# A change to a kernel

A Trainium2 kernel in raw Bass. Each change is traced through the code before it is run; then its result is given, and at the end why.

## The inputs

From the reference program:

~~~python
kernel_name = 'mk_decoder_postln_d1_seqx_r4_aee5e3'
~~~

The reference program's inputs, by name, type and shape:

~~~text
x: float32 [8, 256, 256]
ctx_1024: float32 [8, 256, 256]
L0_attn_A_log: float32 [256, 16]
L0_attn_W_B: float32 [16, 256]
L0_attn_W_C: float32 [256, 16]
L0_attn_D_skip: float32 [256]
L0_attn_log_dt: float32 [256]
L0_attn_W_in: float32 [512, 256]
L0_attn_b_in: float32 [512]
L0_attn_W_out: float32 [256, 256]
L0_attn_b_out: float32 [256]
L0_attn_ln_g: float32 [256]
L0_attn_ln_b: float32 [256]
L0_xattn_igate_w: float32 [8, 768]
L0_xattn_igate_b: float32 [8]
L0_xattn_fgate_w: float32 [8, 768]
L0_xattn_fgate_b: float32 [8]
L0_xattn_norm_w: float32 [256]
L0_ffn_gate_w: float32 [6, 256]
L0_ffn_gate_b: float32 [6]
L0_ffn_ew1: float32 [6, 256, 256]
L0_ffn_ew2: float32 [6, 256, 256]
L0_ffn_ew3: float32 [6, 256, 256]
L0_ffn_fc1: float32 [256, 256]
L0_ffn_fc2: float32 [256, 256]
L0_ffn_fc3: float32 [256, 256]
~~~

## The kernel

This version passes the check below. Parts that the changes do not touch are left out, as marked.

~~~python
import math
import concourse.bass as bass
from concourse import mybir
F32 = mybir.dt.float32
F32R = mybir.dt.float32r
BF16 = mybir.dt.bfloat16
I32 = mybir.dt.int32
ALU = mybir.AluOpType
ACT = mybir.ActivationFunctionType
X = mybir.AxisListType.X
P = 128
B, S, D = 8, 256, 256
T = B * S // P
KC = D // P
NG = 4
GT = T // NG
GN = GT * P
NS = 16
NH, DH = 8, 32
HG = P // DH
DV = DH + 1
NE = 6
# ... lines 23 to 26 left out
C_LOGDT, C_DSKIP, C_BIN, C_LNG, C_LNB, C_ALOG, C_GB = 0, 2, 4, 8, 10, 12, 44
N_COLS = 46
def build(nc, x, ctx, ctx_t, cols, rows, win_t, wb_t, wc_t, wout_t, gates_t, moe_w, router_t, out):
    class Region:
        def __init__(self, start):
            self.at = start
        def __call__(self, name, shape, dt=F32):
            size = int(np_prod(shape[1:])) * (2 if dt == BF16 else 4)
            t = nc.alloc_sbuf_tensor_at(name, shape, dt, offset=self.at)
            self.at += (size + 31) // 32 * 32
            return t
# ... lines 38 to 42 left out
    keep = Region((nc.sbuf_base + 31) // 32 * 32)
    x_tm = keep("x_tm", [P, T, D])
    x1 = keep("x1", [P, T, D])
    xq_t = keep("xq_t", [P, KC, B * S])
    acc = keep("acc", [P, T, D])
    z_t = acc[:, :, :].rearrange("p t d -> p (t d)").rearrange("p (c n) -> p c n", c=KC)
    split_at = keep.at
# ... lines 50 to 56 left out
    onehot_f = keep("onehot_f", [2 * NH, NH, P])
    onehot = keep("onehot", [2 * NH, NH, P], F32R)
    inv_d = keep("inv_d", [P, P])
    ones = keep("ones", [P, S])
    pow_e = keep("pow_e", [P, 16])
# ... lines 62 to 67 stand in the diff
    gw = keep("gw", [P, 3 * KC, 2 * NH])
    gw_ctx = keep("gw_ctx", [P, KC, 2 * NH])
    stats = keep("stats", [P, T, 6])
    mv = keep("mv", [P, T, 2])
    rstd = keep("rstd", [P, T])
    small = keep("small", [P, T, 2 * NH])
    tok = keep("tok", [P, 4, B * NH])
    wr = keep("wr", [P, KC, NE])
    wrh = keep("wrh", [P, KC, NE], F32R)
    wrl = keep("wrl", [P, KC, NE], F32R)
    raw = keep("raw", [P, 3, KC, D])
    expert0_at = keep.at
    wh0 = keep("wh0", [P, 3, KC, D], F32R)
    wl0 = keep("wl0", [P, 3, KC, D], F32R)
    shared_at = keep.at
    ra = Region(shared_at)
    decay_pow = ra("decay_pow", [P, KC, NS, S])
    xm_t = ra("xm_t", [NS, B * S])
    cx_t = ra("cx_t", [P, KC, B * S])
    win = ra("win", [P, KC, 2 * D])
# ... lines 88 to 96 stand in the diff
    rs = Region(ra_top)
    wout = rs("wout", [P, KC, D])
    woh = rs("woh", [P, KC, D], F32R)
    wol = rs("wol", [P, KC, D], F32R)
    tsteps_i = rs("tsteps_i", [P, S], I32)
    tsteps = rs("tsteps", [P, S])
    dt = rs("dt", [P, KC])
    dt_mean = rs("dt_mean", [P, 1])
    log_a = rs("log_a", [P, KC, NS])
    b_in2 = rs("b_in2", [P, 4])
# ... lines 107 to 112 left out
    rb = Region(shared_at)
    kbd = [rb(f"kbd{i}", [P, KC, HG, S]) for i in range(2)]
    ctb = [rb(f"ctb{i}", [P, 2, D]) for i in range(2)]
# ... lines 116 to 135 left out
    rr_ = Region(split_at)
    gsel = rr_("gsel", [P, 2, 2, 2, B, NH])
    fa = rr_("fa", [P, S])
    fe = rr_("fe", [P, S])
    fl = rr_("fl", [P, S])
    fm = rr_("fm", [P, S])
    ls = rr_("ls", [P, S])
    fcum = rr_("fcum", [P, S])
    g = rr_("g", [P, S])
    mx = rr_("mx", [P, S])
    nmx = rr_("nmx", [P, S])
    mld = rr_("mld", [P, S])
    em = rr_("em", [P, S])
    e1 = rr_("e1", [P, P])
# ... lines 150 to 155 stand in the diff
    sil = re_("sil", [P, KC, GN])
    hbuf = re_("hbuf", [P, KC, GN])
    hh = [re_(f"hh{i}", [P, KC, GN], F32R) for i in range(2)]
    hl = [re_(f"hl{i}", [P, KC, GN], F32R) for i in range(2)]
    wh, wl = [wh0, wh1], [wl0, wl1]
    lg = re_("lg", [P, T, NE])
    pe_ = re_("pe_", [P, T, NE])
    pr = re_("pr", [P, T, NE])
    eq = re_("eq", [P, T, NE])
    kk = re_("kk", [P, T, NE])
    oh1 = re_("oh1", [P, T, NE])
    p1 = re_("p1", [P, T, NE])
    oh2 = re_("oh2", [P, T, NE])
    ge = re_("ge", [P, T, NE])
    lgt = re_("lgt", [NE, B * S])
    m1 = re_("m1", [P, T])
    m2 = re_("m2", [P, T])
    km = re_("km", [P, T])
    rw = re_("rw", [P, T])
    assert max(rs.at, rb.at, re_.at) <= nc.sbuf_usable_end, (rs.at, rb.at, re_.at)
    ps = nc.alloc_psum_tensor("ps", [P, 8, 512], F32)
# ... lines 177 to 179 left out
    def sem(name):
        assert name not in names
        names[name] = nc.alloc_semaphore(name)
        return names[name]
    def wait(eng, s, n):
        if not isinstance(n, int) or n > 0:
            eng.wait_ge(s, n)
# ... lines 187 to 192 stand in the diff
    s_mirror, s_mir, s_mirc = sem("mirror_made"), sem("bproj_mirrored"), sem("bproj_mirror_copied")
    s_tstep_i, s_edt, s_ea = (
        sem(n) for n in ("tstep_i", "exp_log_dt", "exp_a_log"))
    s_decay_step = sem("decay_step")
    s_dmul, s_dexp, s_amean, s_am_sb, s_am_t, s_amt_sb, s_pad, s_toep = (
        sem(n) for n in ("decay_scaled", "decay_exp", "decay_summed", "decay_mean_copied", "decay_mean_t",
                         "decay_mean_t_copied", "decay_stored", "toeplitz_loaded"))
    s_dtm, s_bias, s_bin2, s_winf, s_wih, s_wil, s_woh, s_wol, s_gwc = (
        sem(n) for n in ("dt_mean_copied", "bias_summed", "bias_made", "win_scaled", "win_hi", "win_lo", "wout_hi",
                         "wout_lo", "gate_ctx_weights"))
    lns = [{k: sem(f"{k}_{i}") for k in ("stats", "aggr", "vareps", "rstd", "normed", "turned", "hi", "lo")}
           for i in range(2)]
    s_proj, s_projc, s_x2b, s_bp, s_bps, s_conv, s_xm, s_xmt, s_xmtc = (
        sem(n) for n in ("projected", "projected_copied", "x2b_made", "bproj_summed", "bproj_scaled", "conv_done",
                         "conv_copied", "conv_t", "conv_t_copied"))
    s_wcd, s_u, s_y, s_yh, s_yl, s_o, s_r, s_st1, s_ag1, s_ve1, s_rs1, s_x1, s_x1t, s_q, s_g = (
        sem(n) for n in ("mixed", "skip_added", "gated", "gated_hi", "gated_lo", "out_projected", "residual1",
                         "stats_r1", "aggr_r1", "vareps_r1", "rstd_r1", "x1_made", "x1_turned", "q_copied",
                         "gates_summed"))
    s_gc, s_gs, s_gt, s_fa, s_fe, s_fl, s_em, s_e1, s_wx, s_gh, s_gl, s_tt, s_tok, s_gmd = (
        sem(n) for n in ("gates_copied", "gates_ordered", "gates_turned", "f_abs", "f_exp", "f_ln", "exp_neg_max",
                         "carry_weight", "key_weight", "gm_hi", "gm_lo", "rows_turned", "rows_copied", "gm_stored"))
    s_row_step = sem("row_step")
    s_kz, s_vone = sem("kbd_cleared"), sem("value_ones")
    s_in = [sem(f"batch_loaded{i}") for i in range(2)]
    (s_vs, s_vm, s_vb, s_wv, s_free, s_sc, s_dec, s_c, s_st, s_sbd, s_int, s_car, s_n0, s_n1, s_sq, s_ss, s_nrm,
     s_nre, s_rec, s_rec2, s_var, s_vare, s_rsd, s_rr, s_hn, s_hw, s_r2) = (
        sem(n) for n in ("v_summed", "v_mean", "v_centred", "v_weighted", "batch_freed", "scores_ready", "decay_done",
# ... lines 221 to 224 left out
    s_nr0 = sem("norm_positive")
    s_raw, s_wh, s_wl, s_wr2, s_ab, s_sil, s_h, s_hh, s_hl, s_yr, s_acc = (
        sem(n) for n in ("raw_loaded", "expert_hi", "expert_lo", "router_split", "up_ready", "silu_done",
                         "hidden_done", "hidden_hi", "hidden_lo", "down_ready", "acc_done"))
    s_lg, s_lgc, s_gate, s_pexp = sem("logits_summed"), sem("logits_copied"), sem("gating_step"), sem("router_exp")
    s_fst, s_fag, s_fve, s_frs, s_fout, s_store = (
        sem(n) for n in ("stats_out", "aggr_out", "vareps_out", "rstd_out", "out_made", "out_stored"))
# ... lines 232 to 235 left out
    with block_cm as block:
        @block.sync
        def _(sp):
# ... lines 239 to 251 left out
            sp.wait_ge(s_const, 1)
# ... lines 253 to 263 left out
            sp.wait_ge(s_q, 2 * NG)
            cxv = ctx_t.rearrange("(c h p) n -> p c h n", h=HG, p=DH)
            ctv = ctx.rearrange("(t p) d -> p t d", p=P)
            def load(b, i):
# ... lines 268 to 275 left out
                sp.dma_start(qb[i][:], xq_t[:, :, bass.ds(b * S, S)]).then_inc(s_in[i], 16)
            for i in range(2):
                load_static(sp, nc, i, kbd, ctb, qb, gmb, cxv, ctv, gmd, xq_t, s_in)
# ... lines 279 to 282 left out
            for e in range(1, NE + 1):
# ... lines 284 to 286 left out
            for n in range(NG):
                sp.wait_ge(s_fout, GT * (n + 1))
                sp.dma_start(ov[:, n * GT:(n + 1) * GT, :], acc[:, n * GT:(n + 1) * GT, :]).then_inc(s_store, 16)
            sp.wait_ge(s_store, 16 * NG)
        @block.gpsimd
        def _(pool):
# ... lines 293 to 298 stand in the diff
                             pattern=[[-1, P]], channel_multiplier=1).then_inc(s_ident, 1)
            gp.memset(mirror[:], 0.0).then_inc(s_mirror, 1)
# ... lines 301 to 312 stand in the diff
            pool.wait_ge(s_const, 3)
            for n in range(NG):
                rsqrt(lns[0]["vareps"], n + 1, n * GT, (n + 1) * GT, rstd, lns[0]["rstd"])
            pool.wait_ge(s_wout, 16)
            gp.tensor_copy(woh[:], wout[:]).then_inc(s_woh, 1)
            pool.wait_ge(s_woh, 1)
            gp.tensor_tensor(wol[:], wout[:], woh[:].bitcast(F32), ALU.subtract).then_inc(s_wol, 1)
            pool.wait_ge(s_gw, 16)
            gp.tensor_tensor(gw_ctx[:], gw[:, KC:2 * KC, :], gw[:, 2 * KC:3 * KC, :], ALU.add).then_inc(s_gwc, 1)
            gp.memset(mask_b[:], 0.0).then_inc(s_const, 1)
            gp.memset(ident_b[:], 0.0).then_inc(s_const, 1)
            gp.memset(block_mask[:], 1.0).then_inc(s_const, 1)
            gp.memset(onehot_f[:], 0.0).then_inc(s_const, 1)
            pool.wait_ge(s_const, 7)
            gp.affine_select(out=mask_b[:], in_=mask_b[:], compare_op=ALU.is_ge, fill=MASKED, base=0,
                             pattern=[[0, HG], [1, P]], channel_multiplier=-1).then_inc(s_const, 1)
            gp.affine_select(out=ident_b[:], in_=ident_b[:], compare_op=ALU.not_equal, fill=1.0, base=0,
                             pattern=[[-1, P]], channel_multiplier=1).then_inc(s_const, 1)
            gp.affine_select(out=block_mask[:], in_=block_mask[:], compare_op=ALU.is_ge, fill=0.0, base=0,
                             pattern=[[-DH, HG], [0, DV]], channel_multiplier=1).then_inc(s_const, 1)
            pool.wait_ge(s_const, 10)
            gp.affine_select(out=block_mask[:], in_=block_mask[:], compare_op=ALU.is_ge, fill=0.0, base=DH - 1,
                             pattern=[[DH, HG], [0, DV]], channel_multiplier=-1).then_inc(s_const, 1)
            gp.affine_select(out=onehot_f[:], in_=onehot_f[:], compare_op=ALU.not_equal, fill=1.0, base=0,
                             pattern=[[-1, NH], [0, P]], channel_multiplier=1).then_inc(s_onehot, 1)
            pool.wait_ge(s_onehot, 1)
            gp.affine_select(out=onehot_f[:], in_=onehot_f[:], compare_op=ALU.not_equal, fill=1.0, base=-NH,
                             pattern=[[-1, NH], [0, P]], channel_multiplier=1).then_inc(s_onehot, 1)
            pool.wait_ge(s_onehot, 2)
# ... lines 342 to 354 stand in the diff
            gp.tensor_copy(wrh[:], wr[:]).then_inc(s_wr2, 1)
            pool.wait_ge(s_wr2, 1)
            gp.tensor_tensor(wrl[:], wr[:], wrh[:].bitcast(F32), ALU.subtract).then_inc(s_wr2, 1)
# ... lines 358 to 366 stand in the diff
                gp.memset(vb[i][:, :, :, DH:DV], 1.0).then_inc(s_vone, 1)
            pool.wait_ge(s_tok, 2)
            pool.wait_ge(s_vone, 2)
            for first in (s_vb, s_r2):
                pool.sem_inc(first, 1)
            with pool.Fori(0, B // 2) as it:
                for i in range(2):
# ... lines 374 to 376 left out
                    gp.tensor_tensor(vb[i][:, :, :, 0:DH],
                                     ctb[i][:, :, :].rearrange("p c (h d) -> p c h d", h=NH),
                                     vmean[:, :, :].unsqueeze(3).broadcast_to([P, 2, NH, DH]),
                                     ALU.subtract).then_inc(s_vb, 1)
                    pool.wait_ge(s_vb, b + 2)
                    pool.wait_ge(s_free, b + 2)
                    gp.tensor_tensor(wv[:], vb[i][:, 0, :, :],
                                     tok[:, 3, bass.ds(b * NH, NH)].unsqueeze(2).broadcast_to([P, NH, DV]),
                                     ALU.mult).then_inc(s_wv, 1)
                    pool.wait_ge(s_vare, b + 1)
                    gp.tensor_tensor(rsd[:].rearrange("p a h -> p (a h)"), var[:].rearrange("p a h -> p (a h)"),
                                     pow_e[:, 0:2 * NH], ALU.pow).then_inc(s_rsd, 1)
                    pool.wait_ge(s_hn, b + 2)
                    hnv = hn[:].rearrange("p a h d -> p a (h d)")
                    gp.tensor_tensor(hnv, hnv, norm_w_row.unsqueeze(1).broadcast_to([P, 2, D]),
                                     ALU.mult).then_inc(s_hw, 1)
                    pool.wait_ge(s_hw, b + 1)
                    gp.tensor_tensor(x_tm[:, bass.ds(b * 2, 2), :], hnv, x1[:, bass.ds(b * 2, 2), :],
                                     ALU.add).then_inc(s_r2, 1)
            for n in range(NG):
                rsqrt(lns[1]["vareps"], n + 1, n * GT, (n + 1) * GT, rstd, lns[1]["rstd"])
            for u in range(U):
                e, n = divmod(u, 4)
                for f in range(KC):
                    pool.wait_ge(s_hh, KC * u + f + 1)
                    wait(pool, s_yr, 2 * (u - 1))
                    gp.tensor_tensor(hl[u % 2][:, f, :], hbuf[:, f, :], hh[u % 2][:, f, :].bitcast(F32),
                                     ALU.subtract).then_inc(s_hl, 1)
# ... lines 405 to 412 stand in the diff
            act.wait_ge(s_col, 16)
# ... lines 414 to 420 stand in the diff
                    sc.activation(v, v, ACT.Exp).then_inc(s_dexp, 1)
            def hi_parts(ln, n, first_bank, after=None):
                for c in range(KC):
# ... lines 424 to 447 stand in the diff
            act.wait_ge(s_conv, 1)
            sc.activation(xm[:].rearrange("p c s b -> p (c s b)"), ps[:, 7, 0:2 * NS * B], ACT.Copy).then_inc(s_xm, 1)
# ... lines 450 to 465 stand in the diff
            sc.activation(fa[:], ps[:, 7, S:2 * S], ACT.Abs, bias=col[:, C_GB + 1:C_GB + 2]).then_inc(s_fa, 1)
            act.wait_ge(s_fa, 1)
            sc.activation(fe[:], fa[:], ACT.Exp, scale=-1.0).then_inc(s_fe, 1)
            act.wait_ge(s_fe, 1)
            sc.activation(fl[:], fe[:], ACT.Ln, bias=1.0).then_inc(s_fl, 1)
            act.wait_ge(s_row_step, 6)
            sc.activation(wx[:], g[:, 0:P], ACT.Exp, bias=nr127[:, 0:1]).then_inc(s_wx, 1)
            act.wait_ge(s_row_step, 5)
            sc.activation(e1[:], mx[:, P:S], ACT.Exp, scale=-1.0, bias=mx[:, P - 1:P]).then_inc(s_e1, 1)
            act.wait_ge(s_row_step, 8)
            sc.activation(em[:], mld[:], ACT.Exp, scale=-1.0).then_inc(s_em, 1)
            act.sem_inc(s_dec, 2)
            act.sem_inc(s_n0, 1)
            with act.Fori(0, B // 2) as it:
                for i in range(2):
                    b = it * 2 + i
                    for gi in range(4):
                        act.wait_ge(s_sc, b * 4 + (gi + 1))
                        act.wait_ge(s_c, b * 4 + (gi + 1))
                        sc.activation(dec[:, gi % 2, :, :].rearrange("p h s -> p (h s)"), ps[:, gi % 2, :],
# ... lines 486 to 488 left out
                    sc.activation(nm[:, 0, :, :].rearrange("p h d -> p (h d)"), ps[:, 4, 0:NH * DV],
                                  ACT.Copy).then_inc(s_n0, 1)
# ... lines 491 to 493 left out
                    sc.activation(sq[:], nm[:, :, :, 0:DH], ACT.Square).then_inc(s_sq, 1)
            def silu(u):
                for f in range(KC):
                    act.wait_ge(s_ab, KC * u + f + 1)
                    wait(act, s_h, KC * (u - 1) + f + 1)
                    sc.activation(sil[:, f, :], ps[:, 2 * f, :], ACT.Silu).then_inc(s_sil, 1)
                    act.wait_ge(s_h, KC * u + f + 1)
                    wait(act, s_yr, 2 * (u - 1))
                    sc.activation(hh[u % 2][:, f, :], hbuf[:, f, :], ACT.Copy).then_inc(s_hh, 1)
            hi_parts(lns[1], 0, 6)
            hi_parts(lns[1], 1, 4)
# ... lines 505 to 507 left out
            for u in range(1, U):
# ... lines 509 to 514 left out
                elif u == 4:
                    act.wait_ge(s_gate, 1)
                    sc.activation(pe_[:], lg[:], ACT.Exp, scale=-1.0).then_inc(s_pexp, 1)
        @block.vector
        def _(dve):
            v = nc.vector
            def moments(n, src, sems):
                st, ag, ve, rs_ = sems
                for t in range(n * GT, (n + 1) * GT):
                    v.bn_stats(stats[:, t, :], src[:, t, :]).then_inc(st, 1)
                for t in range(n * GT, (n + 1) * GT):
                    dve.wait_ge(st, t + 1)
                    v.bn_aggr(mv[:, t, :], stats[:, t, :]).then_inc(ag, 1)
                dve.wait_ge(ag, (n + 1) * GT)
                v.tensor_scalar(rstd[:, n * GT:(n + 1) * GT], mv[:, n * GT:(n + 1) * GT, 1], EPS, None,
                                ALU.add).then_inc(ve, 1)
            def normalise(n, src, sems, done_norm, dst):
                dve.wait_ge(sems[3], n + 1)
                for t in range(n * GT, (n + 1) * GT):
                    v.tensor_scalar(dst(t), src[:, t, :], mv[:, t, 0:1], rstd[:, t:t + 1],
                                    ALU.subtract, ALU.mult).then_inc(done_norm, 1)
            def stats_of(n, src, sems, done_norm, dst):
                moments(n, src, sems)
                normalise(n, src, sems, done_norm, dst)
            v.memset(inv_d[:], 1.0 / D).then_inc(s_inv, 1)
            dve.wait_ge(s_col, 16)
            v.tensor_scalar(log_a[:], col[:, C_ALOG:C_ALOG + KC * NS].rearrange("p (c s) -> p c s", c=KC),
# ... lines 542 to 546 left out
            v.tensor_tensor(log_a[:], log_a[:], dt[:].unsqueeze(2).broadcast_to([P, KC, NS]), ALU.mult)\
                .then_inc(s_decay_step, 1)
            dve.wait_ge(s_decay_step, 3)
            v.tensor_scalar(log_a[:], log_a[:], LOG_FLOOR, -1.0, ALU.min, ALU.mult).then_inc(s_decay_step, 1)
            dve.wait_ge(s_tstep_i, 1)
# ... lines 552 to 568 stand in the diff
                    v.tensor_tensor(xl[:, c, n * GN:(n + 1) * GN], ps[:, first_bank + c, :],
# ... lines 570 to 605 stand in the diff
                for dup in range(2):
                    v.tensor_copy(gsel[:, c, :, dup, :, :], gv[:, c, :, :, :]).then_inc(s_gs, 1)
            dve.wait_ge(s_gt, 1)
            dve.wait_ge(s_fa, 1)
            v.tensor_scalar(fm[:], ps[:, 7, S:2 * S], col[:, C_GB + 1:C_GB + 2], 0.0, ALU.add, ALU.min)\
# ... lines 611 to 613 left out
            v.tensor_tensor(ls[:], fm[:], fl[:], ALU.subtract).then_inc(s_row_step, 1)
            dve.wait_ge(s_row_step, 2)
            v.tensor_tensor_scan(fcum[:], ones[:], ls[:], 0.0, ALU.mult, ALU.add).then_inc(s_row_step, 1)
            dve.wait_ge(s_row_step, 3)
            v.scalar_tensor_tensor(g[:], ps[:, 7, 0:S], col[:, C_GB:C_GB + 1], fcum[:], ALU.add, ALU.subtract)\
# ... lines 619 to 622 left out
            v.tensor_scalar(nr127[:], mx[:, P - 1:P], -1.0, None, ALU.mult).then_inc(s_row_step, 1)
            v.tensor_scalar(nmx[:], mx[:], -1.0, None, ALU.mult).then_inc(s_row_step, 1)
            v.tensor_tensor(mld[:], fcum[:], mx[:], ALU.add).then_inc(s_row_step, 1)
# ... lines 626 to 629 left out
            H = B * NH
            v.tensor_tensor(gm[H:, 0, :], g[H:, :], gm[H:, 0, :].bitcast(F32), ALU.subtract).then_inc(s_gl, 1)
            v.tensor_tensor(gm[H:, 1, :], nmx[H:, :], gm[H:, 1, :].bitcast(F32), ALU.subtract).then_inc(s_gl, 1)
            dve.wait_ge(s_tt, 1)
            v.tensor_copy(tok[:, 0:3, :].rearrange("p k r -> p (k r)"), ps[:, 6, 0:3 * H]).then_inc(s_tok, 1)
            v.tensor_scalar(tok[:, 3, :], ps[:, 6, 3 * H:4 * H], QK_SCALE, None, ALU.mult).then_inc(s_tok, 1)
# ... lines 636 to 639 left out
            with dve.Fori(0, B // 2) as it:
                for i in range(2):
# ... lines 642 to 647 left out
                    v.tensor_scalar(vmean[:], vsum[:], 1.0 / DH, None, ALU.mult).then_inc(s_vm, 1)
# ... lines 649 to 698 left out
            ln = lns[1]
            ln_sems = (ln["stats"], ln["aggr"], ln["vareps"], ln["rstd"])
# ... lines 701 to 704 left out
                normalise(n, x_tm, ln_sems, ln["normed"], lambda t: acc[:, t, :])
# ... lines 706 to 778 left out
        def _(pe):
            te = nc.tensor
            def three(out_, wh_, wl_, rh_, rl_, first, last):
                te.matmul(out_, wh_, rh_, start=first, stop=False)
                te.matmul(out_, wl_, rh_, start=False, stop=False)
                return te.matmul(out_, wh_, rl_, start=False, stop=last)
# ... lines 785 to 789 left out
            pe.wait_ge(s_win, 16)
            for j in range(4):
                for c in range(KC):
                    last = te.matmul(ps[:, 7, 200 + j:201 + j], win[:, c, j * P:(j + 1) * P],
                                     col[:, C_LNB + c:C_LNB + c + 1], start=c == 0, stop=c == KC - 1)
            last.then_inc(s_bias, 1)
            def turn(lnx, n, src, first_bank, banks_read):
                pe.wait_ge(lnx["normed"], GT * (n + 1))
                wait(pe, lnx["lo"], banks_read)
                for c in range(KC):
                    for k in range(GT):
                        last_ = te.transpose(tile_ps(first_bank + c, k), src[:, n * GT + k, c * P:(c + 1) * P],
                                             ident[:])
                    last_.then_inc(lnx["turned"], 1)
            def project(n):
                pe.wait_ge(lns[0]["lo"], KC * (n + 1))
                pe.wait_ge(s_wil, 1)
                for j in range(4):
                    wait(pe, s_projc, 4 * (n - 1) + j + 1)
                    for c in range(KC):
                        sl = slice(n * GN, (n + 1) * GN)
                        last_ = three(ps[:, 2 + j, :], wih[:, c, j * P:(j + 1) * P], wil[:, c, j * P:(j + 1) * P],
                                      xh[:, c, sl], xl[:, c, sl], c == 0, c == KC - 1)
                    last_.then_inc(s_proj, 1)
            def b_proj(n):
                pe.wait_ge(s_projc, 4 * n + KC)
                pe.wait_ge(s_wb, 16)
                for k in range(GT):
                    t = n * GT + k
                    o = (t % 2) * NS * B + t // 2
                    for c in range(KC):
                        last_ = te.matmul(ps[:, 6, o:o + NS * B:B], xq_t[:, c, t * P:(t + 1) * P], wb[:, c, :],
                                          start=c == 0, stop=c == KC - 1)
                last_.then_inc(s_bp, 1)
            def decay_sums(q):
                pe.wait_ge(s_dexp, KC * (q + 1))
                for s in range(4 * q, 4 * q + 4):
                    for half in range(2):
                        for c in range(KC):
                            last_ = te.matmul(ps[:, 7, half * NS + s:half * NS + s + 1],
# ... lines 830 to 850 stand in the diff
            te.matmul(ps[:, 6, 0:2 * NS * B], mirror[:], bproj[:].rearrange("p c s b -> p (c s b)"),
                      start=True, stop=True).then_inc(s_mir, 1)
            pe.wait_ge(s_mirc, 1)
            pe.wait_ge(s_toep, 16)
            for s in range(NS):
# ... lines 856 to 858 left out
                last = te.matmul(o, toep[:, s, 0:P], bmir[:, 1, s, :], start=False, stop=True)
            last.then_inc(s_conv, 1)
            pe.wait_ge(s_xm, 1)
            pe.wait_ge(s_projc, 4 * NG)
            pe.wait_ge(lns[0]["lo"], KC * NG)
            for n in range(NG):
                for k in range(GT):
                    t = n * GT + k
                    last = te.transpose(ps[0:NS, n, k * P:(k + 1) * P], xm[:, t % 2, :, t // 2], ident[:])
                last.then_inc(s_xmt, 1)
            def mix(n):
                pe.wait_ge(s_xmtc, n + 1)
                pe.wait_ge(s_wc, 16)
                for c in range(KC):
                    wait(pe, s_u, KC * (n - 1) + c + 1)
                    te.matmul(ps[:, 4 + c, :], wc[:, c * P:(c + 1) * P], xm_t[:, n * GN:(n + 1) * GN],
                              start=True, stop=True).then_inc(s_wcd, 1)
            def out_project(n):
                pe.wait_ge(s_xmtc, NG)
                pe.wait_ge(s_wol, 1)
                pe.wait_ge(s_yl, KC * (n + 1))
# ... lines 880 to 887 stand in the diff
                pe.wait_ge(s_x1, GT * (n + 1))
                wait(pe, s_q, KC * n)
                for c in range(KC):
                    for k in range(GT):
                        last_ = te.transpose(tile_ps(c, k), x1[:, n * GT + k, c * P:(c + 1) * P], ident[:])
                    last_.then_inc(s_x1t, 1)
                pe.wait_ge(s_q, KC * (n + 1))
                pe.wait_ge(s_gwc, 1)
                pe.wait_ge(s_cxt, 16)
                for k in range(GT):
                    t = n * GT + k
                    for c in range(KC):
                        te.matmul(ps[:, 6, t * 16:(t + 1) * 16], xq_t[:, c, t * P:(t + 1) * P], gw[:, c, :],
                                  start=c == 0, stop=False)
                    for c in range(KC):
# ... lines 903 to 914 stand in the diff
                    last = te.transpose(ps[:, 7, i * S + c * P:i * S + (c + 1) * P],
                                        gsel[:, c, i, :, :, :].rearrange("p a b h -> p (a b h)"), ident[:])
            last.then_inc(s_gt, 1)
            H = B * NH
            pe.wait_ge(s_em, 1)
            pe.wait_ge(s_e1, 1)
            pe.wait_ge(s_wx, 1)
            for k, src in enumerate((em[0:H, 0:P], em[0:H, P:S], e1[0:H, :], wx[0:H, :])):
                last = te.transpose(ps[:, 6, k * H:(k + 1) * H], src, ident[0:H, 0:H])
            last.then_inc(s_tt, 1)
            pe.wait_ge(s_tok, 2)
            pe.wait_ge(s_const, 12)
            pe.wait_ge(s_onehot, 3)
            pe.sem_inc(s_free, 2)
            with pe.Fori(0, B // 2) as it:
                for i in range(2):
                    b = it * 2 + i
                    def scores(gi):
# ... lines 933 to 943 left out
                        for h in range(HG):
                            last_ = te.matmul(ps[:, 2 + gi % 2, h * P:(h + 1) * P],
                                              kbd[i][:, hg, h, c * P:(c + 1) * P], qb[i][:, hg, c * P:(c + 1) * P],
                                              start=True, stop=True)
                        last_.then_inc(s_sc, 1)
                    def numerator(gi):
# ... lines 950 to 952 left out
                        for h in range(HG):
                            hd = hg * HG + h
                            last_ = te.matmul(ps[:, 4 + c, hd * DV:(hd + 1) * DV], cmat[:, gi, h, :],
# ... lines 956 to 962 left out
                    for hg in range(2):
                        last = te.matmul(ps[:, 7, hg * HG * DV:(hg + 1) * HG * DV], ctb[i][:, 0, hg * P:(hg + 1) * P],
# ... lines 965 to 973 left out
                    for hg in range(2):
                        last = te.matmul(ps[:, 6, hg * HG * DV:(hg + 1) * HG * DV], qb[i][:, hg, P:S],
# ... lines 976 to 982 left out
            def up(u):
                e, n = divmod(u, 4)
                pe.wait_ge(s_wl, 3 * (e + 1))
                sl = slice(n * GN, (n + 1) * GN)
                for f in range(KC):
                    wait(pe, s_h, KC * (u - 1) + f + 1)
                    for m in range(2):
                        for c in range(KC):
                            fs = slice(f * P, (f + 1) * P)
                            last_ = three(ps[:, 2 * f + m, :], wh[e % 2][:, m, c, fs], wl[e % 2][:, m, c, fs],
                                          xh[:, c, sl], xl[:, c, sl], c == 0, c == KC - 1)
                    last_.then_inc(s_ab, 1)
            def down(u):
                e, n = divmod(u, 4)
                pe.wait_ge(s_hl, KC * (u + 1))
                for k in range(GT):
                    wait(pe, s_acc, GT * (u - 1) + 2 * (k // 2) + 2)
                    for f in range(KC):
                        last_ = three(ps[:, 4 + k // 2, (k % 2) * D:(k % 2 + 1) * D],
# ... lines 1002 to 1005 left out
            def logits(n):
                pe.wait_ge(s_wr2, 2)
                wait(pe, s_lgc, n - 1)
                for c in range(KC):
                    sl = slice(n * GN, (n + 1) * GN)
                    last_ = three(ps[0:NE, 6 + n % 2, :], wrh[:, c, :], wrl[:, c, :], xh[:, c, sl], xl[:, c, sl],
# ... lines 1012 to 1022 left out
            for u in range(2, U):
# ... lines 1024 to 1029 left out
                elif u == 4:
                    pe.wait_ge(s_lgc, NG)
                    for t in range(T):
                        last = te.transpose(ps[:, 7, t * NE:(t + 1) * NE], lgt[:, t * P:(t + 1) * P],
# ... lines 1034 to 1090 left out
~~~

## The check

Each version is built for the chip and then run in the instruction-level simulator with its race detector on. The run must end, and the outputs must be finite and agree with the reference within bounds. A version can fail by a data race, a semaphore race, a deadlock, NaN or inf, wrong values, a read of memory that it has not written, or a refusal by the build. The simulator fills memory that was never written with NaN and refuses most reads of bytes that still belong to an earlier tile.

## Change 1, to the kernel above

~~~diff
--- before.py
+++ after.py
@@ -62,6 +62,7 @@
     prio = keep("prio", [P, NE])
     col = keep("col", [P, N_COLS])
     row = keep("row", [P, 2 * D + NE])
+    b_half = row[:, 0:D]
     b_out_row, norm_w_row, gate_b_row = row[:, 0:D], row[:, D:2 * D], row[:, 2 * D:]
     wb = keep("wb", [P, KC, NS])
     wc = keep("wc", [NS, D])
@@ -88,9 +89,6 @@
     ra_top = ra.at
     rt = Region(shared_at)
     toep = rt("toep", [P, NS, S])
-    yh = rt("yh", [P, KC, GN], F32R)
-    yl = rt("yl", [P, KC, GN], F32R)
-    ybuf = rt("ybuf", [P, KC, GN])
     rw_ = Region(expert0_at)
     wih = rw_("wih", [P, KC, 2 * D], F32R)
     wil = rw_("wil", [P, KC, 2 * D], F32R)
@@ -150,6 +148,11 @@
     wx = rr_("wx", [P, P])
     nr127 = rr_("nr127", [P, 1])
     gm = rr_("gm", [P, 2, S], F32R)
+    assert rr_.at <= split_at + 16384 + 32
+    ry_ = Region(rr_.at)
+    yh = [r(f"yh{i}", [P, KC, GN], F32R) for i, r in enumerate((rt, ry_))]
+    yl = [r(f"yl{i}", [P, KC, GN], F32R) for i, r in enumerate((rt, ry_))]
+    ybuf = [r(f"ybuf{i}", [P, KC, GN]) for i, r in enumerate((rt, ry_))]
     re_ = Region(shared_at)
     wh1 = re_("wh1", [P, 3, KC, D], F32R)
     wl1 = re_("wl1", [P, 3, KC, D], F32R)
@@ -187,6 +190,7 @@
     s_col, s_row, s_win, s_wb, s_wc, s_wout, s_gw, s_wr, s_cxt = (
         sem(f"loaded_{n}") for n in ("col", "row", "win", "wb", "wc", "wout", "gw", "wr", "cxt"))
     s_x = [sem(f"loaded_x{n}") for n in range(NG)]
+    s_bhalf = sem("b_out_halved")
     s_const = sem("constants_made")
     s_ident, s_inv = sem("ident_made"), sem("inv_made")
     s_onehot = sem("onehot_made")
@@ -293,6 +297,8 @@
             gp = nc.gpsimd
             gp.memset(zpad[:], 0.0).then_inc(s_const, 1)
             gp.iota(tsteps_i[:], [[1, S]], base=0, channel_multiplier=0).then_inc(s_tstep_i, 1)
+            gp.memset(pow_e[:], -0.5).then_inc(s_const, 1)
+            gp.memset(ones[:], 1.0).then_inc(s_const, 1)
             gp.memset(ident[:], 0.0).then_inc(s_ident, 1)
             pool.wait_ge(s_ident, 1)
             gp.affine_select(out=ident[:], in_=ident[:], compare_op=ALU.not_equal, fill=1.0, base=0,
@@ -301,12 +307,6 @@
             pool.wait_ge(s_mirror, 1)
             gp.affine_select(out=mirror[:], in_=mirror[:], compare_op=ALU.not_equal, fill=1.0, base=1 - P,
                              pattern=[[1, P]], channel_multiplier=1).then_inc(s_mirror, 1)
-            pool.wait_ge(s_winf, KC)
-            gp.tensor_copy(wih[:], win[:]).then_inc(s_wih, 1)
-            pool.wait_ge(s_wih, 1)
-            gp.tensor_tensor(wil[:], win[:], wih[:].bitcast(F32), ALU.subtract).then_inc(s_wil, 1)
-            gp.memset(pow_e[:], -0.5).then_inc(s_const, 1)
-            gp.memset(ones[:], 1.0).then_inc(s_const, 1)
             def rsqrt(eps_sem, n, lo, hi, src, done):
                 pool.wait_ge(eps_sem, n)
                 gp.tensor_tensor(src[:, lo:hi], src[:, lo:hi], pow_e[:, 0:hi - lo], ALU.pow).then_inc(done, 1)
@@ -342,13 +342,11 @@
             gp.tensor_copy(onehot[:], onehot_f[:]).then_inc(s_onehot, 1)
             gp.iota(prio[:], [[-1, NE]], base=NE, channel_multiplier=0,
                     allow_small_or_imprecise_dtypes=True).then_inc(s_const, 1)
-            pool.wait_ge(s_row, 16)
-            for t in range(T):
-                pool.wait_ge(lns[0]["normed"], t + 1)
-                gp.tensor_tensor(x_tm[:, t, :], x_tm[:, t, :], x_tm[:, t, :], ALU.add).then_inc(s_x2b, 1)
-            for t in range(T):
-                pool.wait_ge(s_x2b, t + 1)
-                gp.tensor_tensor(x_tm[:, t, :], x_tm[:, t, :], b_out_row, ALU.add).then_inc(s_x2b, 1)
+            pool.wait_ge(s_bhalf, 1)
+            for n in range(NG):
+                pool.wait_ge(lns[0]["normed"], GT * (n + 1))
+                xg = x_tm[:, n * GT:(n + 1) * GT, :]
+                gp.tensor_tensor(xg, xg, b_half.unsqueeze(1).broadcast_to([P, GT, D]), ALU.add).then_inc(s_x2b, 1)
             pool.wait_ge(s_proj, 4 * NG)
             split_expert(pool, gp, nc, raw, wh, wl, s_raw, s_wh, s_wl, 0)
             pool.wait_ge(s_wr, 16)
@@ -358,9 +356,11 @@
             for n in range(NG):
                 for c in range(KC):
                     pool.wait_ge(s_yh, KC * n + c + 1)
-                    gp.tensor_tensor(yl[:, c, :], ybuf[:, c, :], yh[:, c, :].bitcast(F32),
+                    gp.tensor_tensor(yl[n % 2][:, c, :], ybuf[n % 2][:, c, :], yh[n % 2][:, c, :].bitcast(F32),
                                      ALU.subtract).then_inc(s_yl, 1)
-                rsqrt(s_ve1, n + 1, n * GT, (n + 1) * GT, rstd, s_rs1)
+                if n >= 1:
+                    rsqrt(s_ve1, n, (n - 1) * GT, n * GT, rstd, s_rs1)
+            rsqrt(s_ve1, NG, T - GT, T, rstd, s_rs1)
             pool.wait_ge(s_g, NG)
             for i in range(2):
                 gp.memset(kbd[i][:], 0.0).then_inc(s_kz, 1)
@@ -405,8 +405,9 @@
                 if n == 1 and e < NE:
                     wait(pool, s_yr, 2 * 4 * e)
                     split_expert(pool, gp, nc, raw, wh, wl, s_raw, s_wh, s_wl, e + 1)
-                if e == NE:
-                    rsqrt(s_fve, n + 1, n * GT, (n + 1) * GT, rstd, s_frs)
+                if e == NE and n >= 1:
+                    rsqrt(s_fve, n, (n - 1) * GT, n * GT, rstd, s_frs)
+            rsqrt(s_fve, NG, T - GT, T, rstd, s_frs)
         @block.scalar
         def _(act):
             sc = nc.scalar
@@ -414,7 +415,7 @@
             sc.activation(dt[:], col[:, C_LOGDT:C_LOGDT + KC], ACT.Exp).then_inc(s_edt, 1)
             act.wait_ge(s_decay_step, 1)
             sc.activation(log_a[:], log_a[:], ACT.Exp).then_inc(s_ea, 1)
-            for q in range(4):
+            def powers(q):
                 for c in range(KC):
                     act.wait_ge(s_dmul, 4 * (KC * q + c + 1))
                     v = decay_pow[:, c, 4 * q:4 * q + 4, :]
@@ -424,24 +425,39 @@
                     act.wait_ge(ln["turned"], KC * n + c + 1)
                     sc.activation(xh[:, c, n * GN:(n + 1) * GN], ps[:, first_bank + c, :], ACT.Copy)\
                         .then_inc(ln["hi"], 1)
-            def projections(n):
-                for j in range(4):
+            def x_proj(n):
+                for j in range(KC):
                     act.wait_ge(s_proj, 4 * n + j + 1)
                     act.wait_ge(s_bin2, 1)
-                    dst = xq_t if j < KC else z_t
-                    sc.activation(dst[:, j % KC, n * GN:(n + 1) * GN], ps[:, 2 + j, :],
-                                  ACT.Identity if j < KC else ACT.Silu,
+                    sc.activation(xq_t[:, j, n * GN:(n + 1) * GN], ps[:, 2 + j, :], ACT.Identity,
                                   bias=b_in2[:, j:j + 1]).then_inc(s_projc, 1)
+            def gate_z(n):
+                for j in range(KC, 2 * KC):
+                    act.wait_ge(s_proj, 4 * n + j + 1)
+                    sc.activation(z_t[:, j % KC, n * GN:(n + 1) * GN], ps[:, 2 + j, :], ACT.Silu,
+                                  bias=b_in2[:, j:j + 1]).then_inc(s_projc, 1)
+            powers(0)
+            act.wait_ge(s_winf, KC)
+            sc.activation(wih[:], win[:], ACT.Copy).then_inc(s_wih, 1)
+            act.wait_ge(s_bias, 1)
+            sc.activation(dt_mean[:], ps[:, 7, 32:33], ACT.Copy).then_inc(s_dtm, 1)
             hi_parts(lns[0], 0, 0)
+            powers(1)
+            x_proj(0)
+            powers(2)
+            hi_parts(lns[0], 1, 0)
+            powers(3)
+            gate_z(0)
             act.wait_ge(s_amean, 1)
             sc.activation(amean[:], ps[:, 7, 0:2 * NS], ACT.Copy).then_inc(s_am_sb, 1)
-            sc.activation(dt_mean[:], ps[:, 7, 32:33], ACT.Copy).then_inc(s_dtm, 1)
+            x_proj(1)
             act.wait_ge(s_am_t, 1)
             sc.activation(amean_t[:], ps[0:2 * NS, 7, 64:64 + P], ACT.Copy).then_inc(s_amt_sb, 1)
-            for n in range(NG):
-                if n + 1 < NG:
-                    hi_parts(lns[0], n + 1, 0)
-                projections(n)
+            gate_z(1)
+            for n in range(2, NG):
+                hi_parts(lns[0], n, 0)
+                x_proj(n)
+                gate_z(n)
             act.wait_ge(s_mir, 1)
             sc.activation(bmir[:].rearrange("p c s b -> p (c s b)"), ps[:, 6, 0:2 * NS * B], ACT.Copy)\
                 .then_inc(s_mirc, 1)
@@ -450,16 +466,16 @@
             for n in range(NG):
                 act.wait_ge(s_xmt, n + 1)
                 sc.activation(xm_t[:, n * GN:(n + 1) * GN], ps[0:NS, n, :], ACT.Copy).then_inc(s_xmtc, 1)
-            for n in range(NG + 1):
+            for n in range(NG + 2):
                 if n < NG:
                     for c in range(KC):
                         act.wait_ge(s_y, KC * n + c + 1)
-                        wait(act, s_o, 2 * n)
-                        sc.activation(yh[:, c, :], ybuf[:, c, :], ACT.Copy).then_inc(s_yh, 1)
-                if n >= 1:
+                        wait(act, s_o, 2 * (n - 1))
+                        sc.activation(yh[n % 2][:, c, :], ybuf[n % 2][:, c, :], ACT.Copy).then_inc(s_yh, 1)
+                if n >= 2:
                     for c in range(KC):
-                        act.wait_ge(s_x1t, KC * (n - 1) + c + 1)
-                        sc.activation(xq_t[:, c, (n - 1) * GN:n * GN], ps[:, c, :], ACT.Copy).then_inc(s_q, 1)
+                        act.wait_ge(s_x1t, KC * (n - 2) + c + 1)
+                        sc.activation(xq_t[:, c, (n - 2) * GN:(n - 1) * GN], ps[:, c, :], ACT.Copy).then_inc(s_q, 1)
             act.wait_ge(s_g, NG)
             sc.activation(small[:].rearrange("p t g -> p (t g)"), ps[:, 6, 0:T * 2 * NH], ACT.Copy).then_inc(s_gc, 1)
             act.wait_ge(s_gt, 1)
@@ -552,17 +568,11 @@
             v.tensor_copy(tsteps[:], tsteps_i[:]).then_inc(s_decay_step, 1)
             dve.wait_ge(s_decay_step, 5)
             dve.wait_ge(s_decay_step, 4)
-            for q in range(4):
+            def exponents(q):
                 for c in range(KC):
                     for s in range(4 * q, 4 * q + 4):
                         v.tensor_scalar(decay_pow[:, c, s, :], tsteps[:], log_a[:, c, s:s + 1], None, ALU.mult)\
                             .then_inc(s_dmul, 1)
-            dve.wait_ge(s_win, 16)
-            dve.wait_ge(s_bias, 1)
-            v.tensor_tensor(b_in2[:], ps[:, 7, 200:204], col[:, C_BIN:C_BIN + 4], ALU.add).then_inc(s_bin2, 1)
-            for c in range(KC):
-                v.tensor_scalar(win[:, c, :], win[:, c, :], col[:, C_LNG + c:C_LNG + c + 1], None, ALU.mult)\
-                    .then_inc(s_winf, 1)
             def lo_parts(ln, n, first_bank):
                 for c in range(KC):
                     dve.wait_ge(ln["hi"], KC * n + c + 1)
@@ -570,36 +580,69 @@
                                     xh[:, c, n * GN:(n + 1) * GN].bitcast(F32), ALU.subtract)\
                         .then_inc(ln["lo"], 1)
             ln = lns[0]
-            for n in range(NG + 1):
-                if n < NG:
-                    dve.wait_ge(s_x[n], 16)
-                    stats_of(n, x_tm, (ln["stats"], ln["aggr"], ln["vareps"], ln["rstd"]), ln["normed"],
-                             lambda t: x1[:, t, :])
-                if n >= 1:
-                    lo_parts(ln, n - 1, 0)
+            ln1_sems = (ln["stats"], ln["aggr"], ln["vareps"], ln["rstd"])
+            def moments1(n):
+                dve.wait_ge(s_x[n], 16)
+                moments(n, x_tm, ln1_sems)
+            def normalise1(n):
+                normalise(n, x_tm, ln1_sems, ln["normed"], lambda t: x1[:, t, :])
+            moments1(0)
+            exponents(0)
+            normalise1(0)
+            dve.wait_ge(s_win, 16)
+            dve.wait_ge(s_bias, 1)
+            v.tensor_tensor(b_in2[:], ps[:, 7, 200:204], col[:, C_BIN:C_BIN + 4], ALU.add).then_inc(s_bin2, 1)
+            for c in range(KC):
+                v.tensor_scalar(win[:, c, :], win[:, c, :], col[:, C_LNG + c:C_LNG + c + 1], None, ALU.mult)\
+                    .then_inc(s_winf, 1)
+            exponents(1)
+            dve.wait_ge(s_wih, 1)
+            v.tensor_tensor(wil[:], win[:], wih[:].bitcast(F32), ALU.subtract).then_inc(s_wil, 1)
+            lo_parts(ln, 0, 0)
+            moments1(1)
+            exponents(2)
+            normalise1(1)
+            exponents(3)
+            lo_parts(ln, 1, 0)
+            moments1(2)
+            normalise1(2)
+            dve.wait_ge(s_row, 16)
+            v.tensor_scalar(b_half, b_out_row, 0.5, None, ALU.mult).then_inc(s_bhalf, 1)
+            moments1(3)
+            normalise1(3)
+            lo_parts(ln, 2, 0)
+            lo_parts(ln, 3, 0)
             dve.wait_ge(s_bp, NG)
             dve.wait_ge(s_dtm, 1)
             v.tensor_scalar(bproj[:].rearrange("p c s b -> p (c s b)"), ps[:, 6, 0:2 * NS * B], dt_mean[:, 0:1],
                             None, ALU.mult).then_inc(s_bps, 1)
-            for n in range(NG + 1):
+            dve.wait_ge(s_proj, 4 * NG)
+            dve.wait_ge(s_projc, 4 * NG)
+            r1_sems = (s_st1, s_ag1, s_ve1, s_rs1)
+            for n in range(NG + 2):
                 if n < NG:
+                    yb = ybuf[n % 2]
                     for c in range(KC):
                         sl = slice(n * GN, (n + 1) * GN)
                         dve.wait_ge(s_wcd, KC * n + c + 1)
-                        wait(dve, s_yl, KC * (n - 1) + c + 1)
-                        v.scalar_tensor_tensor(ybuf[:, c, :], xq_t[:, c, sl], col[:, C_DSKIP + c:C_DSKIP + c + 1],
+                        wait(dve, s_yl, KC * (n - 2) + c + 1)
+                        v.scalar_tensor_tensor(yb[:, c, :], xq_t[:, c, sl], col[:, C_DSKIP + c:C_DSKIP + c + 1],
                                                ps[:, 4 + c, :], ALU.mult, ALU.add).then_inc(s_u, 1)
+                    for c in range(KC):
                         dve.wait_ge(s_u, KC * n + c + 1)
-                        v.tensor_tensor(ybuf[:, c, :], ybuf[:, c, :], z_t[:, c, sl], ALU.mult).then_inc(s_y, 1)
-                if n >= 1:
+                        v.tensor_tensor(yb[:, c, :], yb[:, c, :], z_t[:, c, n * GN:(n + 1) * GN], ALU.mult)\
+                            .then_inc(s_y, 1)
+                if n >= 2:
+                    normalise(n - 2, x_tm, r1_sems, s_x1, lambda t: x1[:, t, :])
+                if 1 <= n <= NG:
                     m = n - 1
-                    dve.wait_ge(s_x2b, 2 * T)
+                    dve.wait_ge(s_x2b, m + 1)
                     for k in range(2):
                         dve.wait_ge(s_o, 2 * m + k + 1)
                         xt = x_tm[:, m * GT + 2 * k:m * GT + 2 * k + 2, :].rearrange("p t d -> p (t d)")
-                        v.tensor_tensor(xt, ps[:, 2 + k, :], xt, ALU.add).then_inc(s_r, 1)
+                        v.scalar_tensor_tensor(xt, xt, 2.0, ps[:, 2 + k, :], ALU.mult, ALU.add).then_inc(s_r, 1)
                     dve.wait_ge(s_r, 2 * n)
-                    stats_of(m, x_tm, (s_st1, s_ag1, s_ve1, s_rs1), s_x1, lambda t: x1[:, t, :])
+                    moments(m, x_tm, r1_sems)
             dve.wait_ge(s_gc, 1)
             gv = small[:].rearrange("p (b c) (i h) -> p c i b h", c=2, i=2)
             for c in range(2):
@@ -830,21 +873,23 @@
                                               decay_pow[:, c, s, half * P:(half + 1) * P], inv_d[:, 0:1],
                                               start=c == 0, stop=c == KC - 1)
                 return last_
-            for q in range(4):
-                pe.wait_ge(s_bin2, 1)
-                last = decay_sums(q)
-                if q == 1:
-                    turn(lns[0], 0, x1, 0, 0)
-            last.then_inc(s_amean, 1)
+            turn(lns[0], 0, x1, 0, 0)
+            pe.wait_ge(s_bin2, 1)
+            pe.wait_ge(s_dtm, 1)
+            decay_sums(0)
+            project(0)
+            decay_sums(1)
+            turn(lns[0], 1, x1, 0, KC)
+            decay_sums(2)
+            decay_sums(3).then_inc(s_amean, 1)
+            project(1)
             pe.wait_ge(s_am_sb, 1)
-            pe.wait_ge(s_dtm, 1)
             te.transpose(ps[0:2 * NS, 7, 64:64 + P], amean[:], ident[:]).then_inc(s_am_t, 1)
-            for n in range(NG):
-                if n + 1 < NG:
-                    turn(lns[0], n + 1, x1, 0, KC * (n + 1))
+            b_proj(0)
+            for n in range(2, NG):
+                turn(lns[0], n, x1, 0, KC * n)
                 project(n)
-                if n >= 1:
-                    b_proj(n - 1)
+                b_proj(n - 1)
             b_proj(NG - 1)
             pe.wait_ge(s_bps, 1)
             pe.wait_ge(s_mirror, 2)
@@ -880,8 +925,8 @@
                 for k in range(GT):
                     wait(pe, s_r, 2 * (n - 1) + k // 2 + 1)
                     for c in range(KC):
-                        last_ = three(ps[:, 2 + k // 2, (k % 2) * D:(k % 2 + 1) * D], yh[:, c, k * P:(k + 1) * P],
-                                      yl[:, c, k * P:(k + 1) * P], woh[:, c, :], wol[:, c, :], c == 0, c == KC - 1)
+                        last_ = three(ps[:, 2 + k // 2, (k % 2) * D:(k % 2 + 1) * D], yh[n % 2][:, c, k * P:(k + 1) * P],
+                                      yl[n % 2][:, c, k * P:(k + 1) * P], woh[:, c, :], wol[:, c, :], c == 0, c == KC - 1)
                     if k % 2:
                         last_.then_inc(s_o, 1)
             def gates(n):
@@ -903,12 +948,13 @@
                         last_ = te.matmul(ps[:, 6, t * 16:(t + 1) * 16], cx_t[:, c, t * P:(t + 1) * P],
                                           gw_ctx[:, c, :], start=False, stop=c == KC - 1)
                 last_.then_inc(s_g, 1)
-            for n in range(NG + 1):
+            for n in range(NG + 2):
                 if n < NG:
                     mix(n)
-                if n >= 1:
+                if n >= 2:
+                    gates(n - 2)
+                if 1 <= n <= NG:
                     out_project(n - 1)
-                    gates(n - 1)
             pe.wait_ge(s_gs, 4)
             for c in range(2):
                 for i in range(2):
~~~

### Trace

1. Hunks in order.
 - `b_half` aliases `row[:, 0:D]`.
 - `yh`, `yl`, `ybuf` become pairs; slot 0 stays after `toep`, slot 1 sits in `ry_` after `rr_`.
 - New `s_bhalf`.
 - Pool: `pow_e` and `ones` memsets move up; `wih`/`wil` leave Pool.
 - Pool: x2b becomes one add per group (`s_x2b` reaches 4); `rsqrt` trails by one group for r1 and for the final norm.
 - ACT: `powers`, `x_proj`, `gate_z` interleave; `wih` and `dt_mean` copies move; the y loop runs NG+2 trips.
 - DVE: LN1 and `exponents` interleave, `wil` and `b_half` arrive, the r1 loop runs NG+2 trips.
 - PE: the decay, turn and project order changes; yh/yl are indexed; gates lag by two.

2. Does `rr_` meet its assert, and where does slot 1 lie? gsel is 2·2·2·8·8·4 = 2048. Eleven [P,S] tensors are 11264. e1 and wx are 1024, nr127 pads to 32, gm is 2048. The total is 16416 = 16384+32, so `assert rr_.at <= split_at + 16384 + 32` holds with equality. Three slot-1 tensors of 2·512·4 = 4096 end at split_at+28704. The definitions at lines 50 to 56 are left out; xh and xl of [P,KC,B*S] would take 32768 there, so slot 1 would be inside xl.

3. Is xl dead when slot 1 is first written? DVE waits `s_proj, 4*NG` and `s_projc, 4*NG` before the r1 loop, so all project matmuls have finished. yh1 follows `s_y`, and yl1 follows `s_yh`. The next xl writers are LN2's lo_parts on DVE, long after `s_o` 8, which implies PE's last yh/yl reads. The lifetimes are separate.

4. s_const: zpad 1, pow_e 2, ones 3, all from Pool. SP waits 1 and Pool waits 3 before rsqrt. The set behind each count is the same as before, and 7, 10 and later totals are unchanged.

5. Bank 7: do ACT's `dt_mean` read and DVE's `b_in2` read collide? Both come after `s_bias`. The PSUM page of the Trainium skill counts two engines reading one bank and quadrant at once as a collision. ACT first passes `act.wait_ge(s_winf, KC)`, and DVE issues both win scalings after `b_in2` on its strict FIFO, so the ACT read comes later. PE passes `s_bin2` and `s_dtm` before decay_sums(0) writes bank 7. The matmul that makes column 32 is in left-out lines; line 785 to 789 precede the bias matmuls, the only unseen place before them, so `s_bias` would cover it.

6. Phase-one deadlock, run by hand.
 - DVE: moments1(0) → exponents(0) → normalise1(0). The last needs Pool's rsqrt 1, which needs only s_const 3, vareps 1 and the ident/mirror steps.
 - PE: turn(0) at normed 4; decay_sums(0) at s_dexp 2, from ACT powers(0) on s_dmul 4 and 8.
 - ACT: wih on s_winf 2; dt_mean; hi(0) on turned 1, 2.
 - DVE: exponents(1), wil on s_wih, lo(0).
 - PE: project(0) on lo 2 and s_wil.
 - ACT: powers(1), x_proj(0), so s_projc is 2, then powers(2) from exponents(2).
 - PE: decay(1), turn(1) on normed 8 and lo 2.
 - ACT: hi(1), powers(3), gate_z(0), so s_projc is 4. DVE exponents(3) precedes lo(1), so powers(3) does not wait on anything behind it.
 - PE: decay(2), decay(3), s_amean, project(1) with s_projc 1..4 and lo 4.
 - ACT: amean copy, x_proj(1); then PE's transpose on s_am_sb, and amean_t on s_am_t.
 The chain moves at each link.

7. The rest: turn(2) waits normed 12 and lo 4; project(2) waits s_projc 5..8, i.e. x_proj(1) and gate_z(1), both before hi(2) in ACT. b_proj(1) waits 6, b_proj(3) waits 14. The counts keep the meaning 4n+j+1 because ACT orders x0, z0, x1, z1. Pool's four rsqrt calls need only moments, and DVE needs no later Pool item before moments1(3).

8. wih/wil: these lie over wh0/wl0 at expert0_at (4096 each inside 12288). split_expert(0) still follows `s_proj, 4*NG`. The removed Pool waits `s_winf` and `s_wih` reappear on ACT and DVE.

9. Row and x2b: the removed `s_row` wait on Pool is replaced transitively, DVE `s_row` then `s_bhalf` then Pool, which also covers the later `norm_w_row` reads. Values: Pool forms x+b/2; DVE forms 2·(x+b/2)+ps = 2x+b+ps, as before. Pool overwrites group n only after `normed` reaches GT·(n+1), so LN1 has read it. DVE waits `s_x2b, m+1`. in0 is SBUF and in1 PSUM, one PSUM tensor only.

10. y slots. ACT writes yh[n%2] after `s_o, 2*(n-1)`: n=0 and 1 need none, n=2 needs 2 (out_project(0) finished), n=3 needs 4. yl is written after that yh, so it inherits the guard. ybuf: DVE waits `KC*(n-2)+c+1`, which is 1, 2 at n=2 and 3, 4 at n=3. Reads by ACT precede Pool's yl. Each slot is free.

11. r1 deadlock.
 - n=1: DVE u,y(1); out_project(0); moments(0), ve1=1. Pool yl(1) then rsqrt 1.
 - n=2: DVE u,y(2), normalise(0) on rs1 1, giving s_x1 4. PE mix(2), gates(0), which needs s_q 2: ACT does yh(2) (s_y 6, s_o 2) then q(0). Then out_project(1), s_o 4, moments(1).
 - n=3: normalise(1) on rs1 2, after yl(2); gates(1); out_project(2); moments(2).
 - n=4: normalise(2), gates(2), out_project(3), moments(3).
 - n=5: Pool's trailing rsqrt, normalise(3), gates(3), q(3).
 No wait points forward. gates(0) into banks 0 and 1 comes after out_project(0) has passed `s_xmtc, NG`.

12. xq_t overwrite by q(n−2): it follows x1t, which follows DVE's normalise, which follows DVE's u reads of that group. x1 overwrite: the LN1 turns were read before `s_proj` 16.

13. Final norm: could Pool's rsqrt, now after hl of the next unit, deadlock with DVE? hl(u+1) needs DVE's hidden(u+1). If DVE issues hidden(u+1) before the sums and moments of unit u, as the lagged loops elsewhere do, it moves. DVE lines 706 to 778 are left out, so this cannot be settled. On the last unit the trailing call serves group 3.

14. Weighing: nothing printed fails. The riskiest new access is slot 1 over xl, closed by `dve.wait_ge(s_proj, 4 * NG)`. The residual doubt is the unseen DVE order of step 13, and the bank 7 producer. The forecast is that the version passes.

Verdict before the run: it passes the check (chance of passing: 80 in 100).

### Result

The version passed the check.

## Why change 1 passed

A near version failed with a data race:

~~~text
PsumBankConflict: PSUM bank conflict (core 0): PE WRITE(ps) and the earlier DVE READ(ps) both use PSUM bank 7, partitions 0-31, and nothing orders them: the earlier instruction is DVE instruction #28 and engine PE is only synchronized with DVE instructions through #27.
Prior Instruction I-1386 : DVE TensorTensor wait:S[bias_summed]>=1 out=[dt.float32@b_in2_98_set:[[4, 128], [1, 4]]] in=[dt.float32@ps_set+3784:[[4096, 128], [1, 4]], dt.float32@col_66_set+4:[[46, 128], [1, 4]]] op=AluOpType.add  update:S[bias_made]++1
[cut]
~~~

From that version to this one:

~~~diff
--- before.py
+++ after.py
@@ -875,4 +875,6 @@
                 return last_
             turn(lns[0], 0, x1, 0, 0)
+            pe.wait_ge(s_bin2, 1)
+            pe.wait_ge(s_dtm, 1)
             decay_sums(0)
             project(0)
~~~

The easiest place to break was PSUM bank 7. `decay_sums` writes its low columns, while DVE reads columns 200 to 203 for `b_in2` and ACT reads column 32 for `dt_mean`. Both reads stand behind `exponents(0)` and `powers(0)` on their engines, so the `s_dexp` wait in `decay_sums(0)` implies neither. This was already so before the change for all four groups; the change moved both reads earlier, and the `dt_mean` read from after `s_amean` to before the decay sums. The two lines `pe.wait_ge(s_bin2, 1)` and `pe.wait_ge(s_dtm, 1)` order PE after both.

The near version lacks exactly these lines. Its message names the DVE TensorTensor with output `b_in2` and input at `ps_set+3784`, which is 7·512 + 200. PE was synchronized only through DVE instruction #27, likely the last `normalise1(0)` that `turn` waited for through `normed`; the read is #28. The PE write is not named; it is likely the first `decay_sums(0)` matmul. Different columns do not help: the Trainium skill's PSUM page says engines collide by bank and 32-partition quadrant, and the message applies that rule. The near version lacks the `s_dtm` wait too, so by the code the ACT read is exposed likewise; the message does not report it. In the kernel before the change, `pe.wait_ge(s_bin2, 1)` stood before every `decay_sums`, and `dt_mean` was read after `s_amean`.

On a chip. No chip run of this version is shown, and a pass in the simulator leaves that open.

The trace in hindsight. The forecast was right. Step 5 decided it: it names both bank 7 readers and the two PE waits that the near version lacks. Step 14 ranked slot 1 over `xl` as riskiest; its closing line `dve.wait_ge(s_proj, 4 * NG)` holds, but the fault shown by a run lies at step 5's place. Recounted: 2048 + 11264 + 1024 + 32 + 2048 = 16416, and 16416 + 3·4096 = 28704. Steps 2 and 3 assumed the `xh`/`xl` definitions, step 5 the maker of column 32, and step 13 the DVE order of the last loop, all left out. The pass settles these doubts for the simulator only.

To carry over. When a reordering moves reads of a PSUM bank, or rewrites the loop that held the waits for them, check that the next writer of that bank and quadrant on another engine is ordered after each read, by a wait on the read's own semaphore or by one that implies it, even where the columns differ; a wait on earlier work of the same engine does not cover them.
